# A change to a kernel

A Trainium2 kernel in raw Bass. Each change is traced through the code before it is run; then its result is given, and at the end why.

## The inputs

From the reference program:

~~~python
kernel_name = 'mk_seq_preln_d1_jaxref_r4_2c2511'
_drawn_inputs = setup_inputs
def setup_inputs(seed: int=0):
    np.random.seed(seed)
    _w = jnp.asarray
    def _L0_attn_setup():
        import jax, jax.numpy as jnp
        import numpy as np
        B, N, D = (4, 1024, 256)
        H, DH = (16, 64)
        EPS = 1e-06
        key = jax.random.key(seed)
        ks = jax.random.split(key, 6)
        s = 1.0 / np.sqrt(D)
        return {'x': jax.random.normal(ks[0], (B, N, D), dtype=jnp.float32), 'Wq': jax.random.normal(ks[1], (D, H * DH), dtype=jnp.float32) * s, 'Wk': jax.random.normal(ks[2], (D, H * DH), dtype=jnp.float32) * s, 'Wv': jax.random.normal(ks[3], (D, H * DH), dtype=jnp.float32) * s, 'Wo': jax.random.normal(ks[4], (H * DH, D), dtype=jnp.float32) * s, 'bo': jnp.zeros((D,), dtype=jnp.float32)}
    _L0_attn_in = _L0_attn_setup()
    def _L0_ffn_setup():
        import jax, jax.numpy as jnp
        import numpy as np
        import math
        BETA = 0.9
        THRESHOLD = 1.0
        NUM_STEPS = 5
        ALPHA = 2.0
        @jax.custom_vjp
        def spike_fn(u):
            return (u > 0).astype(u.dtype)
        def _spike_fwd(u):
            return (spike_fn(u), u)
        def _spike_bwd(u, g):
            s = jnp.pi / 2.0 * ALPHA * u
            return (g * (ALPHA / 2.0) / (1.0 + s * s),)
        spike_fn.defvjp(_spike_fwd, _spike_bwd)
        key = jax.random.key(seed)
        k1, k2, k3 = jax.random.split(key, 3)
        n_embd = 256
        x = jax.random.normal(k1, (4, 512, n_embd), dtype=jnp.float32)
        W_fc = jax.random.normal(k2, (4 * n_embd, n_embd), dtype=jnp.float32) / math.sqrt(n_embd)
        W_proj = jax.random.normal(k3, (n_embd, 4 * n_embd), dtype=jnp.float32) / math.sqrt(4 * n_embd)
        return {'x': x, 'W_fc': W_fc, 'W_proj': W_proj}
    _L0_ffn_in = _L0_ffn_setup()
    _d = {'L0_attn_x': _L0_attn_in['x'], 'L0_attn_Wq': _L0_attn_in['Wq'], 'L0_attn_Wk': _L0_attn_in['Wk'], 'L0_attn_Wv': _L0_attn_in['Wv'], 'L0_attn_Wo': _L0_attn_in['Wo'], 'L0_attn_bo': _L0_attn_in['bo'], 'L0_ffn_W_fc': _L0_ffn_in['W_fc'], 'L0_ffn_W_proj': _L0_ffn_in['W_proj']}
    _x0 = _d['L0_attn_x']
    _d['L0_attn_x'] = jax.random.normal(jax.random.fold_in(jax.random.key(seed), 1), (4, 2048, 256), dtype=_x0.dtype)
    del _x0
    return _d
def setup_inputs(seed=0):
    import zlib
    import numpy as np
    out = dict(_drawn_inputs(seed))
    spreads = {'L0_attn_bo': (0.0, 0.1)}
    factors = {'L0_attn_Wq': 3.478}
    for name, (base, spread) in spreads.items():
        noise = np.random.default_rng([zlib.crc32(name.encode()), seed]).standard_normal(out[name].shape)
        drawn = base * np.exp(spread * noise) if base else spread * noise
        out[name] = jnp.asarray(drawn.astype(out[name].dtype))
    for name, factor in factors.items():
        out[name] = (out[name] * factor).astype(out[name].dtype)
    return out
~~~

## The kernel

This version passes the check below. Parts that the changes do not touch are left out, as marked.

~~~python
from contextlib import ExitStack
import concourse.bass as bass
import numpy as np
from concourse import mybir
ACT = mybir.ActivationFunctionType
ALU = mybir.AluOpType
AX = mybir.AxisListType
F32 = mybir.dt.float32
F16 = mybir.dt.float16
P = 128
HI, LO = 0, 1
PRODUCTS = ((HI, HI), (HI, LO), (LO, HI))
# ... lines 13 to 15 left out
QK_SCALE = 16.0
FC_SCALE = 16.0
PROJ_SCALE = 256.0
QN_SCALE = 256.0
M_SCALE = 64.0
# ... lines 21 to 24 left out
        for _ in range(steps):
# ... lines 26 to 40 left out
def at(chunk, u):
    return chunk + u // 4, u % 4
def wait_past(eng, sem, count):
    if isinstance(count, int) and count <= 0:
        return
    eng.wait_ge(sem, count)
# ... lines 47 to 51 left out
def build(nc, x_in, Wq_in, Wk_in, Wv_in, Wo_in, bo_in, Wfc_in, Wproj_in, out):
    B, N, D = x_in.shape
    HD = Wq_in.shape[1]
    F = Wfc_in.shape[0]
    DH = 64
    H = HD // DH
    C2 = D // P
    PAIRS = HD // P
    FB = F // P
    TILES = B * N // P
    CHUNKS = TILES // 4
    BATCH_CHUNKS = CHUNKS // B
    HALF = 512
# ... lines 65 to 70 left out
    with ctx:
        def sb(name, shape, dt):
            return ctx.enter_context(nc.sbuf_tensor(name, shape, dt))
        def sem(name):
            return ctx.enter_context(nc.semaphore(name))
        def sems(name, n):
            return [sem(f"{name}{i}") for i in range(n)]
        wq = sb("wq", [P, 2, C2, HD], F16)
        wfcT = sb("wfcT", [P, 2, FB * C2, P], F16)
        wpT = sb("wpT", [P, 2, C2 * FB, P], F16)
        m_all = sb("m_all", [P, B * 2 * PAIRS * D], F16)
        stage = m_all[:, :].bitcast(F32).rearrange("p (w n) -> p w n", w=4)
        ks_all = sb("ks_all", [P, B * HD], F32)
        wnat = ks_all[:, :].bitcast(F16).rearrange("p (w h n) -> p w h n", w=2, h=2)
        qT = sb("qT", [P, 4, 2 * PAIRS, P], F16)
        kacc = qT[:, :, :, :].rearrange("p a b c -> p (a b c)").bitcast(F32).rearrange("p (b n) -> p b n", b=B)
        h = sb("h", [P, 2, 2, FB, HALF], F16)
# ... lines 88 to 95 stand in the diff
        kvT = h_f[:, :, :].rearrange("p a b -> p (a b)").rearrange("p (r j n) -> p r j n", r=2, j=PAIRS)
        h_r = sb("h_r", [P, 2, HALF], F32)
        feat = sb("feat", [P, 2, HD], F32)
        feat16 = sb("feat16", [P, 2, 2, HD], F16)
        xnat = sb("xnat", [P, 4, 2, D], F16)
        xT = sb("xT", [P, 4, 2 * C2, P], F16)
# ... lines 102 to 105 left out
        bo_all = sb("bo_all", [P, D], F32)
# ... lines 107 to 114 left out
        zsum = sb("zsum", [P, 2, H], F32)
        zeps = sb("zeps", [P, 2, H], F32)
        rz = sb("rz", [P, 2, H], F32)
        rk = sb("rk", [P, PAIRS], F32)
        rks = sb("rks", [P, B, PAIRS], F32)
        proj = ctx.enter_context(nc.psum_tensor("proj", [P, 2, HD], F32))
        acc = ctx.enter_context(nc.psum_tensor("acc", [P, 4, HALF], F32))
        consts_ready = sem("consts_ready")
        kvT_zeroed = sem("kvT_zeroed")
        w_loaded = {n: sem(f"w_loaded_{n}") for n in ("k", "fc", "proj", "q", "v", "o", "bo")}
        w_hi = sem("w_hi")
        w_split = sem("w_split")
        w_turned = sems("w_turned", 4)
        xa_loaded = sems("xa_loaded", 4)
        xnT_ready = sems("xnT_ready", 4)
        xnT_spilled = sems("xnT_spilled", 4)
        k_proj, k_neg, k_exp, k_elu = sem("k_proj"), sem("k_neg"), sem("k_exp"), sem("k_elu")
        k_hi, k_lo = sem("k_hi"), sem("k_lo")
# ... lines 133 to 141 stand in the diff
        q_proj, q_neg, q_exp, q_elu = sem("q_proj"), sem("q_neg"), sem("q_exp"), sem("q_elu")
        q_ks, q_z, q_zeps, q_rz = sem("q_ks"), sem("q_z"), sem("q_zeps"), sem("q_rz")
        q_norm, q_hi, q_lo = sem("q_norm"), sem("q_hi"), sem("q_lo")
        qT_ready = sems("qT_ready", 4)
        o_done, x_biased, x2_done = sem("o_done"), sem("x_biased"), sem("x2_done")
        xn2T_ready = sems("xn2T_ready", 4)
        f1_done, h_relu, h_sq, h_hi, h_lo = (sem(n) for n in ("f1_done", "h_relu", "h_sq", "h_hi", "h_lo"))
        f2_done = sem("f2_done")
        spike_steps = sem("spike_steps")
# ... lines 151 to 158 left out
        ln1, ln2 = LayerNorm("ln1"), LayerNorm("ln2")
        block = ctx.enter_context(nc.Block())
        def live(c, u=0):
            return not isinstance(c, int) or 0 <= 4 * c + u < TILES
        def rows(c, u):
            return bass.ds((4 * c + u) * P, P)
        def x2_at(c, u):
            return x2[:, bass.ds((c % 4) * (4 * D) + u * D, D)]
        def m_at(c, part, j):
# ... lines 168 to 173 stand in the diff
                body(first, b)
                end = first + BATCH_CHUNKS - (b == B - 1)
                with eng.Fori(first + 1, end) as c:
                    body(c, None)
            body(CHUNKS - 1, None)
            body(CHUNKS, None)
        def chunks(eng, body):
            for s in range(4):
                body(s, s % 2)
            with eng.Fori(0, (CHUNKS - 4) // 2) as i:
                body(2 * i + 4, 0)
# ... lines 185 to 202 stand in the diff
                wait_apart(sp, k_proj, 4 * c + u - 3, met)
                wait_apart(sp, xnT_spilled[u], 16 * c, met)
                sp.dma_start_transpose(xT[:, u, :, :], xnat[:, u, :, :].rearrange("p h d -> p (h d)")
                                       ).then_inc(xnT_ready[u], 16)
            def spill_xn(c, u):
                wait_apart(sp, xnT_ready[u], 16 * (c + 1), met)
                sp.dma_start(xT_spill[rows(c, u), :], xT[:, u, :, :].rearrange("p a b -> p (a b)")
                             ).then_inc(xnT_spilled[u], 16)
# ... lines 211 to 226 stand in the diff
                    if live(*at(c, u + 6)):
# ... lines 228 to 252 stand in the diff
            def load_xT(c, u):
                wait_apart(sp, q_proj, 4 * c + u - 3, met)
                sp.dma_start(xT[:, u, :, :].rearrange("p a b -> p (a b)"), xT_spill[rows(c, u), :]
                             ).then_inc(xT_loaded[u], 16)
            def load_x_b(c, u):
                wait_apart(sp, x2_done, 4 * c + u - 3, met)
# ... lines 259 to 278 left out
            def b_chunk(s, par):
                for t in range(4):
                    if live(*at(s, t - 5)):
                        c, u = at(s, t - 5)
                        turn_xn2(c, u, (par + (t - 5) // 4) % 2)
                    if live(*at(s, t + 3)):
                        load_xT(*at(s, t + 3))
                    if live(s, t):
                        load_x_b(s, t)
                    if live(*at(s, t - 15)):
# ... lines 289 to 295 stand in the diff
            with sp.Fori(0, (CHUNKS - 6) // 2) as i:
                b_chunk(2 * i + 4, 0)
                b_chunk(2 * i + 5, 1)
            for s in range(CHUNKS - 2, CHUNKS + 4):
                b_chunk(s, s % 2)
            for u in range(4):
                sp.wait_ge(out_stored[u], 16 * CHUNKS)
        @block.tensor
        def _(pe):
            def project(slot, u, w):
                for half in range(2):
                    n = 0
                    for c2 in range(C2):
                        for left, right in PRODUCTS:
                            n += 1
                            mm = pe.matmul(proj[:, slot, half * HALF:(half + 1) * HALF], xT[:, u, left * C2 + c2, :],
# ... lines 312 to 318 left out
            def g_tile(c, u, first):
                pe.wait_ge(k_lo, 4 * c + u + 1)
                for c2 in range(C2):
                    for half in range(2):
                        for n, (left, right) in enumerate(PRODUCTS):
                            mm = pe.matmul(acc[:, c2 * 2 + half, :], xnat[:, u, left, c2 * P:(c2 + 1) * P],
# ... lines 325 to 327 left out
            def a_chunk(c, b):
                for u in range(4):
                    if live(*at(c, u + 1)):
                        k_tile(*at(c, u + 1))
                    if live(*at(c, u - 1)):
                        first = b is not None and u == 1
                        if first:
                            wait_past(pe, g_copied, 4 * b)
                        g_tile(*at(c, u - 1), first)
# ... lines 337 to 350 stand in the diff
                elif kind == "kv":
                    for j in range(4 * i, 4 * i + 4):
                        for c2 in range(C2):
# ... lines 354 to 360 stand in the diff
                mm.then_inc(chain_full, 1)
            def q_tile(c, u):
                pe.wait_ge(xT_loaded[u], 16 * (c + 1))
                wait_past(pe, q_elu, 4 * c + u - 1)
                project(u % 2, u, wq).then_inc(q_proj, 1)
            def o_tile(c, u):
                pe.wait_ge(qT_ready[u], 16 * (c + 1))
                wait_past(pe, x2_done, 4 * c + u)
                n = 0
                for j in range(PAIRS):
                    for left, right in PRODUCTS:
                        n += 1
                        mm = pe.matmul(acc[:, 0, 0:D], qT[:, u, left * PAIRS + j, :], m_at(c, right, j),
                                       start=(n == 1), stop=(n == PAIRS * len(PRODUCTS)))
                mm.then_inc(o_done, 1)
            def f1_block(c, par, f):
# ... lines 377 to 381 left out
                for c2 in range(C2):
                    for left, right in PRODUCTS:
                        n += 1
                        mm = pe.matmul(acc[:, 2 + f % 2, :], wfcT[:, left, f * C2 + c2, :], xn2T[:, par, right * C2 + c2, :],
                                       start=(n == 1), stop=(n == C2 * len(PRODUCTS)))
                mm.then_inc(f1_done, 1)
# ... lines 388 to 441 stand in the diff
                act.wait_ge(ln.stats, 4 * c + u + 1)
                act.activation(logv[:, u:u + 1], mv[:, u, 1:2], ACT.Ln, bias=eps[:, :]).then_inc(ln.log, 1)
                act.wait_ge(ln.log, 4 * c + u + 1)
                act.activation(seed[:, u:u + 1], logv[:, u:u + 1], ACT.Exp, scale=-0.5).then_inc(ln.seed, 1)
            def xn_hi(ln, c, u):
                act.wait_ge(ln.norm, 4 * c + u + 1)
                act.activation(xnat[:, u, HI, :], xn[:, u % 2, :], ACT.Copy).then_inc(ln.hi, 1)
# ... lines 449 to 457 left out
            def k_hi_tile(c, u):
                act.wait_ge(k_elu, 4 * c + u + 1)
                wait_past(act, g_done, 4 * c + u - 1)
                act.activation(feat16[:, u % 2, HI, :], feat[:, u % 2, :], ACT.Copy).then_inc(k_hi, 1)
            def copy_g(b):
                act.wait_ge(g_done, 4 * BATCH_CHUNKS * (b + 1))
# ... lines 464 to 502 stand in the diff
                exp_part(u % 2, u, q_neg, q_exp, 4 * c + u + 1)
            def q_hi_tile(c, u):
                act.wait_ge(q_norm, 4 * c + u + 1)
# ... lines 506 to 508 left out
                act.activation(feat16[:, u % 2, HI, :], feat[:, u % 2, :], ACT.Copy).then_inc(q_hi, 1)
            def xn_hi_b(c, u):
                wait_past(act, xn2T_ready[u], 16 * c)
                xn_hi(ln2, c, u)
            def relu_block(c, f):
                act.wait_ge(f1_done, FB * c + f + 1)
                wait_past(act, h_sq, FB * c + f - 1)
                act.activation(h_r[:, f % 2, :], acc[:, 2 + f % 2, :], ACT.Relu,
                               scale=1.0 / FC_SCALE ** 2).then_inc(h_relu, 1)
            def h_hi_block(c, par, f):
                act.wait_ge(h_sq, FB * c + f + 1)
                wait_past(act, f2_done, 4 * (c - 1))
# ... lines 521 to 542 stand in the diff
            act.wait_ge(w_split, 16)
            chunks(act, b_chunk)
        @block.vector
        def _(dve):
            def ln_stats(ln, src, c, u):
                dve.bn_stats(bn6[:, u, :], src).then_inc(ln.bn, 1)
                wait_apart(dve, ln.bn, 4 * c + u + 1, (consts_ready, 3))
                dve.bn_aggr(mv[:, u, :], bn6[:, u, :]).then_inc(ln.stats, 1)
            def ln_steps(ln, src, c, u):
# ... lines 552 to 560 left out
                dve.tensor_scalar(r1, q, 1.5, r0, ALU.add, ALU.mult).then_inc(ln.newton, 1)
                yield
                dve.wait_ge(ln.newton, n + 3)
                dve.tensor_scalar(xn[:, u % 2, :], src, mv[:, u, 0:1], r1, ALU.subtract, ALU.mult).then_inc(ln.norm, 1)
            def xn_lo(ln, c, u):
                dve.wait_ge(ln.hi, 4 * c + u + 1)
                dve.tensor_tensor(xnat[:, u, LO, :], xn[:, u % 2, :], xnat[:, u, HI, :], ALU.subtract).then_inc(ln.lo, 1)
# ... lines 568 to 586 stand in the diff
            def norm_a(c, u):
                return ln_steps(ln1, x_t[:, u, :], c, u)
            def k_lo_tile(c, u):
                dve.wait_ge(k_hi, 4 * c + u + 1)
                dve.tensor_tensor(feat16[:, u % 2, LO, :], feat[:, u % 2, :], feat16[:, u % 2, HI, :],
# ... lines 592 to 672 stand in the diff
                    wait_past(dve, out_ready, 4 * c + u)
                    dve.tensor_scalar(spikes[:, :], y, level, None, ALU.is_gt).then_inc(spike_steps, 1)
                else:
                    dve.wait_ge(spike_steps, n)
                    dve.scalar_tensor_tensor(out=spikes[:, :], in0=y, scalar=level, in1=spikes[:, :],
                                             op0=ALU.is_gt, op1=ALU.add).then_inc(spike_steps, 1)
            def write_out(c, u):
                dve.wait_ge(spike_steps, 5 * (4 * c + u) + 5)
                wait_past(dve, out_stored[u], 16 * c)
                dve.scalar_tensor_tensor(out=out_t[:, u, :], in0=spikes[:, :], scalar=1.0 / len(THRESHOLDS),
                                         in1=x2_at(c, u), op0=ALU.mult, op1=ALU.add).then_inc(out_ready, 1)
            def q_steps(c, u):
                slot, n = u % 2, 4 * c + u
                heads = feat[:, slot, :].rearrange("p (h d) -> p h d", h=H)
                dve.wait_ge(q_exp, n + 1)
# ... lines 688 to 693 stand in the diff
                dve.tensor_reduce(zsum[:, slot, :], heads, AX.X, ALU.add).then_inc(q_z, 1)
                yield
                dve.wait_ge(q_z, n + 1)
                dve.tensor_scalar(zeps[:, slot, :], zsum[:, slot, :], Z_EPS * QK_SCALE ** 2, 1.0 / QN_SCALE,
                                  ALU.add, ALU.mult).then_inc(q_zeps, 1)
# ... lines 699 to 703 left out
            def residual(c, u):
                dve.wait_ge(o_done, 4 * c + u + 1)
                dve.wait_ge(x_biased, 4 * c + u + 1)
                dve.scalar_tensor_tensor(out=x2_at(c, u), in0=acc[:, 0, 0:D], scalar=1.0 / (QN_SCALE * M_SCALE),
                                         in1=x_t[:, u, :], op0=ALU.mult, op1=ALU.add).then_inc(x2_done, 1)
            def stats_b(c, u):
                wait_apart(dve, x2_done, 4 * c + u + 1, (consts_ready, 3))
                ln_stats(ln2, x2_at(c, u), c, u)
            def square_block(c, f):
                dve.wait_ge(h_relu, FB * c + f + 1)
                wait_past(dve, h_lo, FB * c + f - 3)
# ... lines 715 to 725 stand in the diff
                        write_out(*at(s, t - 14))
                    c, u = at(s, t - 4)
                    norm = ln_steps(ln2, x2_at(c, u), c, u) if live(c, u) else iter(())
                    c, quarter = at(s, t - 9)
                    for k in range(2):
                        next(norm, None)
                        if live(c, quarter):
                            square_block(c, 2 * quarter + k)
                    for _ in norm:
                        pass
                    if live(*at(s, t - 3)):
                        residual(*at(s, t - 3))
                    if live(*at(s, t - 4)):
                        xn_lo(ln2, *at(s, t - 4))
                    if live(*at(s, t - 3)):
                        stats_b(*at(s, t - 3))
# ... lines 742 to 746 left out
        def _(pool):
# ... lines 748 to 771 left out
            def b_chunk(s, par):
                for t in range(4):
                    if live(*at(s, t - 2)):
                        q_lo_tile(*at(s, t - 2))
                        bias_x(*at(s, t - 2))
                    if live(*at(s, t - 1)):
                        normalise_q(*at(s, t - 1))
                    c, quarter = at(s, t - 9)
                    if live(c, quarter):
                        h_lo_block(c, (par + (t - 9) // 4) % 2, 2 * quarter)
                        h_lo_block(c, (par + (t - 9) // 4) % 2, 2 * quarter + 1)
# ... lines 783 to 801 left out
~~~

## The check

Each version is built for the chip and then run in the instruction-level simulator with its race detector on. The run must end, and the outputs must be finite and agree with the reference within bounds. A version can fail by a data race, a semaphore race, a deadlock, NaN or inf, wrong values, a read of memory that it has not written, or a refusal by the build. The simulator fills memory that was never written with NaN and refuses most reads of bytes that still belong to an earlier tile.

## Change 1, to the kernel above

~~~diff
--- before.py
+++ after.py
@@ -88,8 +88,8 @@
         gT = h[:, :, :, :, :].rearrange("p a b c d -> p (a b c d)").bitcast(F32).rearrange(
             "p (b c n) -> p b c n", b=B, c=C2)
         x2 = sb("x2", [P, 16 * D], F32)
-        wv = x2[:, 0:C2 * HD].rearrange("p (c n) -> p c n", c=C2)
-        wo = x2[:, C2 * HD:C2 * HD + PAIRS * D].rearrange("p (j n) -> p j n", j=PAIRS)
+        wo = x2[:, 8 * D:8 * D + PAIRS * D].rearrange("p (j n) -> p j n", j=PAIRS)
+        wv = sb("wv", [P, C2, HD], F32)
         xn2T = sb("xn2T", [P, 2, 2 * C2, HALF], F16)
         wk = xn2T[:, :, :, :].rearrange("p a b c -> p (a b c)").rearrange("p (h c n) -> p h c n", h=2, c=C2)
         h_f = sb("h_f", [P, 4, HALF], F32)
@@ -133,9 +133,9 @@
         k_added = sem("k_added")
         g_done = sem("g_done")
         g_copied = sem("g_copied")
-        chain_full, chain_free = sem("chain_full"), sem("chain_free")
-        ks_copied, rk_ready, rks_ready = sem("ks_copied"), sem("rk_ready"), sem("rks_ready")
-        kvT_ready = sem("kvT_ready")
+        chain_full = sem("chain_full")
+        chain_free = sem("chain_free")
+        rks_ready = sem("rks_ready")
         m_hi = sem("m_hi")
         xT_loaded = sems("xT_loaded", 4)
         xb_loaded = sems("xb_loaded", 4)
@@ -168,6 +168,10 @@
             return m_all[:, bass.ds((c // BATCH_CHUNKS) * (2 * PAIRS * D) + (part * PAIRS + j) * D, D)]
         def ks_at(c):
             return ks_all[:, bass.ds((c // BATCH_CHUNKS) * HD, HD)]
+        def drains(c):
+            return isinstance(c, int) and c >= CHUNKS - 2
+        def y_at(c, u):
+            return acc[:, 1 - (u % 2 if drains(c) else 0), 0:D]
         def quads(eng, body):
             for b in range(B):
                 first = b * BATCH_CHUNKS
@@ -185,18 +189,53 @@
                 body(2 * i + 5, 1)
             for s in range(CHUNKS, CHUNKS + 4):
                 body(s, s % 2)
-        def chain_jobs(b):
-            return ([("ksum column", b, 0)] + [("kv", b, i) for i in range(2)],
-                    [("m", b, i) for i in range(PAIRS // 2)])
-        (kv0, m0), (kv1, m1), (kv2, m2), (kv3, m3) = (chain_jobs(b) for b in range(B))
-        CHAIN = [[("ksum", b, i) for b in range(B) for i in range(2)], kv0 + kv1, m0 + kv2 + m1, kv3 + m2 + m3]
-        JOBS = [j for part in CHAIN for j in part]
+        def kv_jobs(b):
+            return [("ksum column", b, 0)] + [("kv", b, i) for i in range(2)]
+        def m_jobs(b):
+            return [("m", b, i) for i in range(PAIRS // 2)]
+        CHAIN = {1: [("ksum", b, i) for b in range(B) for i in range(2)], 2: kv_jobs(0) + m_jobs(0)}
+        for b in range(1, B):
+            CHAIN[2 * b + 1], CHAIN[2 * b + 2] = kv_jobs(b), m_jobs(b)
+        JOBS = [job for part in CHAIN.values() for job in part]
+        def chain_part(s, t):
+            part = CHAIN.get(4 * s + t, []) if isinstance(s, int) else []
+            return [(JOBS.index(job), *job) for job in part]
+        def through(*job):
+            return JOBS.index(job) + 1
+        def chain_bank(n):
+            return acc[:, 1 + n % 3, :]
+        def flat(w, part):
+            return w[:, part, :, :].rearrange("p c n -> p (c n)")
+        SPLIT = [("k", QK_SCALE, 0, [flat(wk, part) for part in (HI, LO)]),
+                 ("fc", FC_SCALE, 1, [wnat[:, 0, part, :] for part in (HI, LO)]),
+                 ("proj", PROJ_SCALE, 2, [wnat[:, 1, part, :] for part in (HI, LO)]),
+                 ("q", QK_SCALE, 3, [flat(wq, part) for part in (HI, LO)])]
+        def split_of(b, i):
+            _, scale, place, parts = SPLIT[b]
+            piece = slice(i * HALF, (i + 1) * HALF)
+            return 4 * b + i, stage[:, place, piece], parts[HI][:, piece], parts[LO][:, piece], scale
         @block.sync
         def _(sp):
             met = (xa_loaded[0], 16)
             def load_x(c, u, loaded):
                 sp.dma_start(x_t[:, u, :], x_rows[rows(c, u), :]).then_inc(loaded[u], 16)
-            def load_weight(w, dst, src):
+            def load_piece(w, i):
+                blocks, half = slice(2 * i, 2 * i + 2), slice(i % 2 * HALF, (i % 2 + 1) * HALF)
+                if w == "fc":
+                    src = Wfc_in.rearrange("(f p) d -> p f d", p=P)[:, blocks, :]
+                elif w == "o":
+                    src = Wo_in.rearrange("(j p) d -> p j d", p=P)[:, blocks, :]
+                else:
+                    src = {"k": Wk_in, "q": Wq_in, "v": Wv_in, "proj": Wproj_in}[w][i // 2 * P:(i // 2 + 1) * P, half]
+                if w == "v":
+                    dst = wv[:, i // 2, half]
+                elif w == "o":
+                    dst = wo[:, blocks, :]
+                else:
+                    place = [name for name, *_ in SPLIT].index(w)
+                    dst = stage[:, place, i * HALF:(i + 1) * HALF]
+                    if w == "fc":
+                        dst = dst.rearrange("p (f d) -> p f d", f=2)
                 sp.dma_start(dst, src).then_inc(w_loaded[w], 16)
             def turn_xn(c, u):
                 wait_apart(sp, ln1.lo, 4 * c + u + 1, met)
@@ -211,16 +250,22 @@
             def load_x_a(c, u):
                 wait_apart(sp, ln1.norm, 4 * c + u - 3, met)
                 load_x(c, u, xa_loaded)
-            for u in range(4):
-                load_x(0, u, xa_loaded)
-            load_weight("k", stage[:, 0, :].rearrange("p (c n) -> p c n", c=C2), Wk_in.rearrange("(c p) n -> p c n", p=P))
+            load_x(0, 0, xa_loaded)
+            load_x(0, 1, xa_loaded)
+            for i in range(4):
+                load_piece("k", i)
+            load_x(0, 2, xa_loaded)
+            load_x(0, 3, xa_loaded)
             sp.wait_ge(*met)
             turn_xn(0, 0)
             for u in range(4, 6):
                 load_x_a(*at(0, u))
             turn_xn(0, 1)
             spill_xn(0, 0)
-            def a_chunk(c):
+            def turn_weight(w, part, dst):
+                sp.wait_ge(w_split, 8 + 4 * w)
+                sp.dma_start_transpose(dst[:, part, :, :], wnat[:, w, part, :]).then_inc(w_turned[2 * w + part], 16)
+            def a_chunk(c, loads=(), turns=()):
                 for u in range(4):
                     if live(*at(c, u + 2)):
                         turn_xn(*at(c, u + 2))
@@ -228,25 +273,20 @@
                         load_x_a(*at(c, u + 6))
                     if live(*at(c, u + 1)):
                         spill_xn(*at(c, u + 1))
-            def turn_weight(w, part, dst):
-                sp.wait_ge(w_split, 8 + 4 * w)
-                sp.dma_start_transpose(dst[:, part, :, :], wnat[:, w, part, :]).then_inc(w_turned[2 * w + part], 16)
+                    for w in loads:
+                        load_piece(w, u)
+                    if u < len(turns):
+                        turn_weight(*turns[u])
             a_chunk(0)
-            load_weight("fc", stage[:, 1, :].rearrange("p (f d) -> p f d", f=FB), Wfc_in.rearrange("(f p) d -> p f d", p=P))
-            load_weight("v", wv, Wv_in.rearrange("(c p) n -> p c n", p=P))
-            with sp.Fori(1, 5) as c:
+            a_chunk(1, loads=("fc", "v"))
+            with sp.Fori(2, 6) as c:
                 a_chunk(c)
-            load_weight("proj", stage[:, 2, :].rearrange("p (c f) -> p c f", c=C2), Wproj_in.rearrange("(c p) f -> p c f", p=P))
-            load_weight("o", wo, Wo_in.rearrange("(j p) d -> p j d", p=P))
-            for part in (HI, LO):
-                turn_weight(0, part, wfcT)
-            with sp.Fori(5, 9) as c:
+            a_chunk(6, loads=("proj", "o"), turns=[(0, part, wfcT) for part in (HI, LO)])
+            with sp.Fori(7, 10) as c:
                 a_chunk(c)
-            load_weight("q", stage[:, 3, :].rearrange("p (c n) -> p c n", c=C2), Wq_in.rearrange("(c p) n -> p c n", p=P))
-            load_weight("bo", bo_all[:, :], bo_in.partition_broadcast(P))
-            for part in (HI, LO):
-                turn_weight(1, part, wpT)
-            with sp.Fori(9, 14) as c:
+            a_chunk(10, loads=("q",), turns=[(1, part, wpT) for part in (HI, LO)])
+            sp.dma_start(bo_all[:, :], bo_in.partition_broadcast(P)).then_inc(w_loaded["bo"], 16)
+            with sp.Fori(11, 14) as c:
                 a_chunk(c)
             a_chunk(14)
             a_chunk(15)
@@ -289,7 +329,7 @@
                         store_out(*at(s, t - 15))
                     if live(*at(s, t - 2)):
                         if isinstance(s, int) and 4 * s + t - 2 == 0:
-                            sp.wait_ge(chain_full, len(CHAIN[0]))
+                            sp.wait_ge(chain_full, len(CHAIN[1]))
                         turn_q(*at(s, t - 2))
             for s in range(4):
                 b_chunk(s, s % 2)
@@ -337,14 +377,13 @@
             pe.wait_ge(w_split, 4)
             k_tile(0, 0)
             quads(pe, a_chunk)
-            def chain_job(n):
-                kind, b, i = JOBS[n]
-                bank = acc[:, n % 4, :]
-                wait_past(pe, chain_free, n - 3)
+            def chain_job(n, kind, b, i):
+                bank = chain_bank(n)
+                wait_past(pe, chain_free, n - 2)
                 if kind == "ksum":
                     mm = pe.matmul(bank, ones[:, :], kacc[:, b, i * HALF:(i + 1) * HALF], start=True, stop=True)
                 elif kind == "ksum column":
-                    pe.wait_ge(ks_copied, 2 * (b + 1))
+                    pe.wait_ge(chain_free, through("ksum", b, 1))
                     for j in range(PAIRS):
                         o = b * HD + j * P
                         mm = pe.transpose(bank[:, j:j + 1], ks_all[0:1, o:o + P], ones[0:1, 0:1])
@@ -354,7 +393,7 @@
                             mm = pe.matmul(bank[:, (j % 4) * P:(j % 4 + 1) * P], wv[:, c2, j * P:(j + 1) * P],
                                            gT[:, b, c2, j * P:(j + 1) * P], start=(c2 == 0), stop=(c2 == C2 - 1))
                 else:
-                    pe.wait_ge(kvT_ready, 2 * (b + 1))
+                    pe.wait_ge(chain_free, through("kv", b, 1))
                     for j in (2 * i, 2 * i + 1):
                         mm = pe.matmul(bank[:, (j % 2) * D:(j % 2 + 1) * D], kvT[:, b % 2, j, :], wo[:, j, :],
                                        start=True, stop=True)
@@ -388,54 +427,49 @@
             def f2_tile(c, par, u):
                 if u == 0:
                     pe.wait_ge(h_lo, FB * (c + 1))
-                wait_past(pe, spike_steps, 5 * (4 * c + u))
+                wait_past(pe, spike_steps, 5 * (4 * c + u - drains(c)))
                 n = 0
                 for f in range(FB):
                     for left, right in PRODUCTS:
                         n += 1
-                        mm = pe.matmul(acc[:, 1, 0:D], h[:, par, left, f, u * P:(u + 1) * P], wpT[:, right, f::FB, :],
+                        mm = pe.matmul(y_at(c, u), h[:, par, left, f, u * P:(u + 1) * P], wpT[:, right, f::FB, :],
                                        start=(n == 1), stop=(n == FB * len(PRODUCTS)))
                 mm.then_inc(f2_done, 1)
             def b_chunk(s, par):
                 for t in range(4):
                     if live(s, t):
                         q_tile(s, t)
+                    for job in chain_part(s, t):
+                        if job[0] == 0:
+                            pe.wait_ge(k_added, TILES + 1)
+                            pe.wait_ge(g_copied, 4 * B)
+                            pe.wait_ge(consts_ready, 2)
+                            pe.wait_ge(w_loaded["v"], 64)
+                            pe.wait_ge(w_loaded["o"], 64)
+                        chain_job(*job)
                     c, quarter = at(s, t - 9)
                     if live(c, quarter):
+                        if isinstance(c, int) and 4 * c + quarter == 0:
+                            pe.wait_ge(chain_free, len(JOBS))
+                            pe.wait_ge(m_hi, B * PAIRS)
+                            for i in range(4):
+                                pe.wait_ge(w_turned[i], 16)
                         f1_block(c, (par + (t - 9) // 4) % 2, 2 * quarter)
                         f1_block(c, (par + (t - 9) // 4) % 2, 2 * quarter + 1)
-                    if live(*at(s, t - 3)):
-                        o_tile(*at(s, t - 3))
+                    c, u = at(s, t - 3)
+                    if live(c, u):
+                        if isinstance(c, int) and 4 * c + u == 0:
+                            pe.wait_ge(chain_free, through("m", 0, PAIRS // 2 - 1))
+                            pe.wait_ge(m_hi, PAIRS)
+                        o_tile(c, u)
                     c, u = at(s, t - 13)
                     if live(c, u):
+                        if isinstance(c, int) and (c, u) == (CHUNKS - 2, 0):
+                            pe.wait_ge(x2_done, TILES)
                         f2_tile(c, (par + (t - 13) // 4) % 2, u)
-            done = 0
             pe.wait_ge(w_split, 16)
             pe.wait_ge(k_elu, TILES)
-            q_tile(0, 0)
-            q_tile(0, 1)
-            pe.wait_ge(k_added, TILES + 1)
-            pe.wait_ge(g_copied, 4 * B)
-            pe.wait_ge(consts_ready, 3)
-            pe.wait_ge(w_loaded["v"], 16)
-            pe.wait_ge(w_loaded["o"], 16)
-            for part, tile_after in ((0, None), (1, 2), (2, 3), (3, None)):
-                for _job in CHAIN[part]:
-                    chain_job(done)
-                    done += 1
-                if tile_after is not None:
-                    q_tile(0, tile_after)
-            pe.wait_ge(chain_free, len(JOBS))
-            for i in range(4):
-                pe.wait_ge(w_turned[i], 16)
-            o_tile(0, 0)
-            for s in range(1, 4):
-                b_chunk(s, s % 2)
-            with pe.Fori(0, (CHUNKS - 4) // 2) as i:
-                b_chunk(2 * i + 4, 0)
-                b_chunk(2 * i + 5, 1)
-            for s in range(CHUNKS, CHUNKS + 4):
-                b_chunk(s, s % 2)
+            chunks(pe, b_chunk)
         @block.scalar
         def _(act):
             def seed_rstd(ln, c, u):
@@ -464,39 +498,45 @@
                 for bank in range(4):
                     act.activation(gT[:, b, bank // 2, bank % 2 * HALF:(bank % 2 + 1) * HALF], acc[:, bank, :],
                                    ACT.Copy).then_inc(g_copied, 1)
+            def split_hi(b, i):
+                n, src, hi, _, scale = split_of(b, i)
+                act.wait_ge(w_loaded[SPLIT[b][0]], 16 * (i + 1))
+                act.activation(hi, src, ACT.Copy, scale=scale).then_inc(w_hi, 1)
             def xn_hi_a(c, u):
                 wait_past(act, g_done, 4 * c + u - 3)
                 xn_hi(ln1, c, u)
             def a_chunk(c, b):
                 for u in range(4):
-                    if live(*at(c, u + 2)):
-                        seed_rstd(ln1, *at(c, u + 2))
                     if live(*at(c, u - 1)):
                         k_hi_tile(*at(c, u - 1))
+                    if live(*at(c, u + 2)):
+                        xn_hi_a(*at(c, u + 2))
                     if live(c, u):
                         k_exp_tile(c, u)
+                    if live(*at(c, u + 3)):
+                        seed_rstd(ln1, *at(c, u + 3))
+                    if b:
+                        split_hi(b, u)
                     if b and u == 1:
                         copy_g(b - 1)
-                    if live(*at(c, u + 2)):
-                        xn_hi_a(*at(c, u + 2))
             nc.scalar.add_instruction(mybir.InstLoadActFuncSet(
                 act_func_set_id=EXP_LN_SET, name=nc.get_next_instruction_name(), engine=mybir.EngineType.Activation))
             act.wait_ge(consts_ready, 3)
             for u in range(2):
                 seed_rstd(ln1, 0, u)
-            xn_hi_a(0, 0)
-            xn_hi_a(0, 1)
+                xn_hi_a(0, u)
+            for i in range(4):
+                split_hi(0, i)
+            seed_rstd(ln1, 0, 2)
             quads(act, a_chunk)
             copy_g(B - 1)
-            def m_hi_jobs(part):
-                first = sum(len(p) for p in CHAIN[:part])
-                for n, (kind, b, i) in enumerate(CHAIN[part], first):
-                    if kind == "m":
-                        act.wait_ge(chain_full, n + 1)
-                        act.wait_ge(rks_ready, b + 1)
-                        for j in (2 * i, 2 * i + 1):
-                            act.activation(m_at(b * BATCH_CHUNKS, HI, j), acc[:, n % 4, (j % 2) * D:(j % 2 + 1) * D],
-                                           ACT.Copy, scale=rks[:, b, j:j + 1]).then_inc(m_hi, 1)
+            def m_hi_job(n, kind, b, i):
+                if kind == "m":
+                    act.wait_ge(chain_full, n + 1)
+                    act.wait_ge(rks_ready, b + 1)
+                    for j in (2 * i, 2 * i + 1):
+                        act.activation(m_at(b * BATCH_CHUNKS, HI, j), chain_bank(n)[:, (j % 2) * D:(j % 2 + 1) * D],
+                                       ACT.Copy, scale=rks[:, b, j:j + 1]).then_inc(m_hi, 1)
             def q_exp_tile(c, u):
                 act.wait_ge(q_proj, 4 * c + u + 1)
                 wait_past(act, q_lo, 4 * c + u - 1)
@@ -521,22 +561,22 @@
                 act.activation(h[:, par, HI, f, :], h_f[:, f % 4, :], ACT.Copy).then_inc(h_hi, 1)
             def b_chunk(s, par):
                 for t in range(4):
-                    if isinstance(s, int) and s == 0 and t >= 2:
-                        m_hi_jobs(t)
                     if live(*at(s, t - 4)):
                         seed_rstd(ln2, *at(s, t - 4))
                     if live(s, t):
                         q_exp_tile(s, t)
+                    for job in chain_part(s, t):
+                        m_hi_job(*job)
                     c, quarter = at(s, t - 9)
                     if live(c, quarter):
                         relu_block(c, 2 * quarter)
                         relu_block(c, 2 * quarter + 1)
                         h_hi_block(c, (par + (t - 9) // 4) % 2, 2 * quarter)
                         h_hi_block(c, (par + (t - 9) // 4) % 2, 2 * quarter + 1)
+                    if live(*at(s, t - 4)):
+                        xn_hi_b(*at(s, t - 4))
                     if live(*at(s, t - 1)):
                         q_hi_tile(*at(s, t - 1))
-                    if live(*at(s, t - 4)):
-                        xn_hi_b(*at(s, t - 4))
             act.wait_ge(g_done, TILES)
             act.wait_ge(k_lo, TILES)
             act.wait_ge(k_added, TILES + 1)
@@ -568,19 +608,11 @@
             def elu_plus_one(slot, u):
                 return dve.scalar_tensor_tensor(out=feat[:, u % 2, :], in0=proj[:, slot, :], scalar=QK_SCALE,
                                                 in1=feat[:, u % 2, :], op0=ALU.add, op1=ALU.max)
-            split = [0]
-            def split_piece(hi, lo, src, scale):
-                dve.tensor_scalar(hi, src, scale, None, ALU.mult).then_inc(w_hi, 1)
-                split[0] += 1
-                dve.wait_ge(w_hi, split[0])
+            def split_lo(b, i):
+                n, src, hi, lo, scale = split_of(b, i)
+                dve.wait_ge(w_hi, n + 1)
                 dve.scalar_tensor_tensor(out=lo, in0=src, scalar=scale, in1=hi, op0=ALU.mult,
                                          op1=ALU.subtract).then_inc(w_split, 1)
-            flat_k = [wk[:, part, :, :].rearrange("p c n -> p (c n)") for part in (HI, LO)]
-            flat_q = [wq[:, part, :, :].rearrange("p c n -> p (c n)") for part in (HI, LO)]
-            SPLIT = [None,
-                     ("fc", FC_SCALE, 1, [wnat[:, 0, part, :] for part in (HI, LO)]),
-                     ("proj", PROJ_SCALE, 2, [wnat[:, 1, part, :] for part in (HI, LO)]),
-                     ("q", QK_SCALE, 3, flat_q)]
             def stats_a(c, u):
                 wait_apart(dve, xa_loaded[u], 16 * (c + 1), (consts_ready, 3))
                 ln_stats(ln1, x_t[:, u, :], c, u)
@@ -592,81 +624,63 @@
                                   ALU.subtract).then_inc(k_lo, 1)
             def a_chunk(c, b):
                 for u in range(4):
-                    norm = norm_a(*at(c, u + 2)) if live(*at(c, u + 2)) else iter(())
-                    next(norm, None)
+                    if live(*at(c, u + 2)):
+                        for _ in norm_a(*at(c, u + 2)):
+                            pass
+                    if live(*at(c, u + 3)):
+                        stats_a(*at(c, u + 3))
                     if live(*at(c, u - 1)):
                         k_lo_tile(*at(c, u - 1))
-                    next(norm, None)
-                    if b:
-                        name, scale, place, parts = SPLIT[b]
-                        piece = slice(u * HALF, (u + 1) * HALF)
-                        if u == 0:
-                            dve.wait_ge(w_loaded[name], 16)
-                        split_piece(parts[HI][:, piece], parts[LO][:, piece], stage[:, place, piece], scale)
-                    for _ in norm:
-                        pass
+                    if live(*at(c, u + 2)):
+                        xn_lo(ln1, *at(c, u + 2))
                     if live(c, u):
                         dve.wait_ge(k_exp, 4 * c + u + 1)
                         elu_plus_one(u % 2, u).then_inc(k_elu, 1)
-                    if live(*at(c, u + 2)):
-                        xn_lo(ln1, *at(c, u + 2))
-                    if live(*at(c, u + 3)):
-                        stats_a(*at(c, u + 3))
+                    if b:
+                        split_lo(b, u)
             dve.memset(ln16[:, :], float(np.log(QK_SCALE))).then_inc(consts_ready, 1)
             dve.memset(eps[:, :], LN_EPS).then_inc(consts_ready, 1)
             dve.memset(ones[:, :], 1.0).then_inc(consts_ready, 1)
             dve.wait_ge(consts_ready, 3)
-            for u in range(3):
+            for u in range(2):
                 stats_a(0, u)
             for u in range(2):
                 for _ in norm_a(0, u):
                     pass
-            xn_lo(ln1, 0, 0)
-            xn_lo(ln1, 0, 1)
-            dve.wait_ge(w_loaded["k"], 16)
+                xn_lo(ln1, 0, u)
             for i in range(4):
-                piece = slice(i * HALF, (i + 1) * HALF)
-                split_piece(flat_k[HI][:, piece], flat_k[LO][:, piece], stage[:, 0, piece], QK_SCALE)
+                split_lo(0, i)
+            stats_a(0, 2)
             quads(dve, a_chunk)
-            def chain_reads(part):
-                first = sum(len(p) for p in CHAIN[:part])
-                for n, (kind, b, i) in enumerate(CHAIN[part], first):
-                    bank = acc[:, n % 4, :]
-                    dve.wait_ge(chain_full, n + 1)
-                    if kind == "ksum":
-                        o = b * HD + i * HALF
-                        dve.tensor_copy(ks_all[:, o:o + HALF], bank).then_inc(ks_copied, 1)
-                        dve.wait_ge(ks_copied, 2 * b + i + 1)
-                        dve.nop().then_inc(chain_free, 1)
-                    elif kind == "ksum column":
-                        dve.reciprocal(rk[:, :], bank[:, 0:PAIRS]).then_inc(rk_ready, 1)
-                        dve.wait_ge(rk_ready, b + 1)
-                        dve.tensor_scalar(rks[:, b, :], rk[:, :], M_SCALE, None, ALU.mult).then_inc(rks_ready, 1)
-                        dve.wait_ge(rks_ready, b + 1)
-                        dve.nop().then_inc(chain_free, 1)
-                    elif kind == "kv":
-                        if i == 0 and b >= 2:
-                            last_m = max(k for k, j in enumerate(JOBS) if j[:2] == ("m", b - 2))
-                            dve.wait_ge(chain_full, last_m + 1)
-                        src = bank.rearrange("p (j n) -> p j n", j=4)
-                        for head in range(2):
-                            own = slice(head * DH, (head + 1) * DH)
-                            cp = dve.tensor_copy(kvT[own, b % 2, 4 * i:4 * i + 4, own], src[own, :, own])
-                            if head:
-                                cp.then_inc(kvT_ready, 1)
-                        dve.wait_ge(kvT_ready, 2 * b + i + 1)
-                        dve.nop().then_inc(chain_free, 1)
-                    else:
-                        dve.wait_ge(m_hi, PAIRS * b + 2 * i + 2)
-                        dve.wait_ge(rks_ready, b + 1)
-                        for j in (2 * i, 2 * i + 1):
-                            lo = dve.scalar_tensor_tensor(
-                                out=m_at(b * BATCH_CHUNKS, LO, j), in0=bank[:, (j % 2) * D:(j % 2 + 1) * D],
-                                scalar=rks[:, b, j:j + 1], in1=m_at(b * BATCH_CHUNKS, HI, j), op0=ALU.mult, op1=ALU.subtract)
-                        lo.then_inc(chain_free, 1)
+            def chain_read(n, kind, b, i):
+                bank = chain_bank(n)
+                dve.wait_ge(chain_full, n + 1)
+                if kind == "ksum":
+                    o = b * HD + i * HALF
+                    dve.tensor_copy(ks_all[:, o:o + HALF], bank).then_inc(chain_free, 1)
+                elif kind == "ksum column":
+                    dve.reciprocal(rk[:, :], bank[:, 0:PAIRS]).then_inc(chain_free, 1)
+                    dve.wait_ge(chain_free, n + 1)
+                    dve.tensor_scalar(rks[:, b, :], rk[:, :], M_SCALE, None, ALU.mult).then_inc(rks_ready, 1)
+                elif kind == "kv":
+                    if i == 0 and b >= 2:
+                        dve.wait_ge(chain_full, through("m", b - 2, PAIRS // 2 - 1))
+                    src = bank.rearrange("p (j n) -> p j n", j=4)
+                    for head in range(2):
+                        own = slice(head * DH, (head + 1) * DH)
+                        copied = dve.tensor_copy(kvT[own, b % 2, 4 * i:4 * i + 4, own], src[own, :, own])
+                    copied.then_inc(chain_free, 1)
+                else:
+                    dve.wait_ge(m_hi, PAIRS * b + 2 * i + 2)
+                    dve.wait_ge(rks_ready, b + 1)
+                    for j in (2 * i, 2 * i + 1):
+                        lo = dve.scalar_tensor_tensor(
+                            out=m_at(b * BATCH_CHUNKS, LO, j), in0=bank[:, (j % 2) * D:(j % 2 + 1) * D],
+                            scalar=rks[:, b, j:j + 1], in1=m_at(b * BATCH_CHUNKS, HI, j), op0=ALU.mult, op1=ALU.subtract)
+                    lo.then_inc(chain_free, 1)
             def spike_step(c, u, k):
                 n = 5 * (4 * c + u) + k
-                y = acc[:, 1, 0:D]
+                y = y_at(c, u)
                 level = THRESHOLDS[k] * PROJ_SCALE
                 if k == 0:
                     dve.wait_ge(f2_done, 4 * c + u + 1)
@@ -688,6 +702,10 @@
                 elu_plus_one(slot, u).then_inc(q_elu, 1)
                 yield
                 dve.wait_ge(q_elu, n + 1)
+                if isinstance(c, int) and n == 0:
+                    dve.wait_ge(chain_free, through("ksum", 0, 1))
+                if isinstance(c, int) and n == 1:
+                    dve.wait_ge(chain_free, through("ksum", B - 1, 1))
                 dve.tensor_tensor(feat[:, slot, :], feat[:, slot, :], ks_at(c), ALU.mult).then_inc(q_ks, 1)
                 yield
                 dve.wait_ge(q_ks, n + 1)
@@ -715,11 +733,12 @@
                 dve.tensor_tensor(h_f[:, f % 4, :], acc[:, 2 + f % 2, :], h_r[:, f % 2, :], ALU.mult).then_inc(h_sq, 1)
             def b_chunk(s, par):
                 for t in range(4):
-                    if isinstance(s, int) and s == 0:
-                        chain_reads(t)
+                    jobs = chain_part(s, t)
                     q = q_steps(*at(s, t - 1)) if live(*at(s, t - 1)) else iter(())
                     for k in range(5):
                         next(q, None)
+                        for job in jobs[2 * k:2 * k + 2]:
+                            chain_read(*job)
                         if live(*at(s, t - 14)):
                             spike_step(*at(s, t - 14), k)
                     if live(*at(s, t - 14)):
~~~

### Trace

1. Hunks in order.
 - `wv` leaves `x2` for its own buffer; `wo` stays at columns 2048 to 4095 of `x2`.
 - `kvT_ready`, `ks_copied` and `rk_ready` go.
 - `drains` and `y_at` are new: bank of `acc` for f2 output.
 - `CHAIN` becomes a dict by step; `chain_bank` uses banks 1 to 3; `SPLIT` covers k, fc, proj and q.
 - SP loads weights in pieces and places loads and turns in `a_chunk`.
 - PE runs the chain inside `b_chunk`, with a changed `consts_ready` wait and a changed `spike_steps` wait.
 - ACT takes the hi halves of the split, reorders `a_chunk`, and does `m_hi_job` by step.
 - DVE does `split_lo`, `chain_read`, `y_at` in `spike_step`, and `chain_free` waits in `q_steps`.

2. Constants: D=256, HD=1024, PAIRS=8, C2=2, FB=8, TILES=64, CHUNKS=16, BATCH_CHUNKS=4. `wv` adds 2*1024*4 = 8 KiB per partition. The printed large buffers sum to about 189 KiB with it. Several tiles are left out, so the exact total cannot be formed.

3. Does `x2` overwrite `wo` too early? `x2_at` reaches column 2048 at chunk 2, tile 8, whose `residual` is at step 11. The m jobs of batch 3 are part 8 of `CHAIN`. `residual` waits `o_done` 9, and o_tile(2,0) follows those m matmuls on PE, where the Trainium skill says matmuls complete in program order. Closed by `dve.wait_ge(o_done, 4 * c + u + 1)`.

4. Chain numbering: ksum 0-7; batch 0: column 8, kv 9-10, m 11-14; batch 1: 15-21; batch 2: 22-28; batch 3: 29-35; 36 jobs in all. Job n reuses the bank of n-3 and waits `chain_free` >= n-2, which is job n-3's read. For m jobs ACT also reads the bank, but DVE waits `m_hi` `PAIRS * b + 2 * i + 2` before its own read frees it.

5. Could the removed waits expose `rk`? Column 15 rewrites `rk` after the m reads of batch 0, each behind `dve.wait_ge(rks_ready, b + 1)`. `kvT` slot b%2 is rewritten for b=2 only after `chain_full` reaches through("m",0,3)=15. Both are ordered.

6. `pe.wait_ge(consts_ready, 2)`: `ones` is the third memset, so 2 does not cover it. Is `ones` read unwritten? PE has already passed `pe.wait_ge(k_elu, TILES)`; those increments come from DVE instructions after `dve.wait_ge(consts_ready, 3)`. The order is carried by that chain, so the weak wait is harmless.

7. Deadlock at the chain steps. Step 1: DVE issues `elu_plus_one`, then reads ksum 0 and 1, and only at k=1 waits `chain_free` 2; already issued. Tile 1 at step 2 waits 8, all read in step 1 at k=0..3. Step 2: PE job 11 waits `chain_free` 11, which DVE gives at k=0 and k=1 (jobs 8, 9, 10). DVE's job 11 waits `m_hi` 2; ACT reaches it after q_exp_tile(0,2), which needs `q_lo` 1 from Pool's first act of step 2, fed by `q_hi` at ACT step 1. No cycle. Step 4: `seed_rstd(ln2,0,0)` needs DVE step 3 only. No cycle.

8. Aliases. `kacc` in `qT`: SP waits `chain_full` 8 before the first turn. `gT` in `h` and `kvT` in `h_f`: first rewritten after f1_block(0,0), which waits `chain_free` 36. Bank 1 to 3 use by the chain ends there too. These are closed by `pe.wait_ge(chain_free, len(JOBS))`. Whether the writes over `wnat` in `ks_all` follow the turning DMAs depends on lines left out.

9. Weight pieces: the increment for piece i is waited by `16 * (i + 1)` on a shared semaphore with four DMAs in flight (`split_hi`). The skill warns that two DMAs in flight sharing one semaphore can reach a count early. Is piece 0 certain at 16? The four k loads are issued back to back on SP, and each adds 16 as engines finish, so counts 16, 32 and 48 can in principle be met by mixed increments. This is a possible fault by the chip's rules; whether the detector treats DMAs of one queue as ordered is not shown. It is carried forward as a second candidate.

10. `y_at` in the loop: c is not an int or is below 14, so bank 1. In the drain, c = 14 and 15, the bank is `1 - (u % 2)`: u=0 gives bank 1, u=1 bank 0, u=2 bank 1, u=3 bank 0. Is bank 0 free? At (14,0) PE waits `x2_done` 64, so every `residual` read is done. Fine.

11. `f2_tile` waits `5 * (4 * c + u - drains(c))`. Tile 57 (14,1), bank 0: waits 280, nothing else there. Tile 58 (14,2), bank 1: waits 285, tiles up to 56 read; previous user is tile 56. Correct. Tile 60 (15,0), bank 1: waits 295, covering tile 58. Correct.

12. The first drained tile is 56 (14,0), bank 1. The previous user of bank 1 is tile 55 (13,3), since `drains(13)` is false and its bank is 1. Tile 56 waits 5*(56-1)=275, which is the end of tile 54's five steps. Tile 55's f2 itself already waited 5*55=275, so this wait adds nothing. Does another wait cover tile 55's reads, `spike_steps` 276 to 280?
 - `x2_done` 64: residual of tile 63 is DVE step 66; spikes of tile 55 are step 69. Not covered.
 - `h_lo` 8*15=120: last square of chunk 14 is in DVE step 68, before step 69. Not covered.
 - f1_block(15, 0) and (15, 1) precede it on PE at step 69. Their waits are left out, but the bank reuse for block 121 needs block 119's square, again step 68. Tile 63's `xn2T` needs DVE step 67.
 Nothing printed orders them.

13. So PE's `start` matmul for tile 56 into `acc[:, 1, 0:D]` is unordered with DVE's `spike_step(13, 3, k)` reading the same bytes after `f2_done` 56. PE only has two f1 blocks between the two f2 tiles. The skill says a TensorE write and VectorE read on one bank and quadrant at once is a collision.

14. Ranking: the missing order at tile 56 holds on every run of the program, with the 275 count as its deciding number; the shared weight-load counts are a semaphore question met earlier but dependent on how queue order is treated. The forecast is a data race on PSUM bank 1 at the switch into the drain.

Verdict before the run: it fails with a data race (chance of passing: 10 in 100).

### Result

The version failed with a semaphore race.

~~~text
SemaphoreRace: Activation (I-5290) waits for semaphore $102 w_loaded_k >= 16, which can be met by SP (I-54) (incremented it to 16) and also by SP (I-57) (incremented it to 64): on hardware the wait may pass after either.
~~~

## Trying a fix

Step 9 found this: Activation's `split_hi` wait `w_loaded_k` >= 16 can follow SP's I-54 (to 16) or I-57 (to 64). `fc`, `proj` and `q` are waited for in the same form; here each piece gets its own semaphore. The patch also mends step 12's separate bank-1 gap through `y_at`.

~~~diff
--- before.py
+++ after.py
@@ -122,5 +122,6 @@
         consts_ready = sem("consts_ready")
         kvT_zeroed = sem("kvT_zeroed")
-        w_loaded = {n: sem(f"w_loaded_{n}") for n in ("k", "fc", "proj", "q", "v", "o", "bo")}
+        w_loaded = {n: sem(f"w_loaded_{n}") for n in ("v", "o", "bo")}
+        piece_loaded = {n: sems(f"piece_loaded_{n}", 4) for n in ("k", "fc", "proj", "q")}
         w_hi = sem("w_hi")
         w_split = sem("w_split")
@@ -172,5 +173,5 @@
             return isinstance(c, int) and c >= CHUNKS - 2
         def y_at(c, u):
-            return acc[:, 1 - (u % 2 if drains(c) else 0), 0:D]
+            return acc[:, u % 2 if drains(c) else 1, 0:D]
         def quads(eng, body):
             for b in range(B):
@@ -237,5 +238,6 @@
                     if w == "fc":
                         dst = dst.rearrange("p (f d) -> p f d", f=2)
-                sp.dma_start(dst, src).then_inc(w_loaded[w], 16)
+                loaded = piece_loaded[w][i] if w in piece_loaded else w_loaded[w]
+                sp.dma_start(dst, src).then_inc(loaded, 16)
             def turn_xn(c, u):
                 wait_apart(sp, ln1.lo, 4 * c + u + 1, met)
@@ -501,5 +503,5 @@
             def split_hi(b, i):
                 n, src, hi, _, scale = split_of(b, i)
-                act.wait_ge(w_loaded[SPLIT[b][0]], 16 * (i + 1))
+                act.wait_ge(piece_loaded[SPLIT[b][0]][i], 16)
                 act.activation(hi, src, ACT.Copy, scale=scale).then_inc(w_hi, 1)
             def xn_hi_a(c, u):
~~~

Each split piece now has one DMA on its semaphore, so 16 has one meaning; `v` and `o` still wait for all 64. Tile 56 takes bank 0 behind `x2_done` 64, and tile 57 takes bank 1 behind `spike_steps` 280, which covers tile 55. Twelve more semaphores should fit. Left-out lines, notably the order of `wnat` turns before `ks_all` writes, remain the main risk, smaller than the faults closed. Chance of passing: 80 in 100.

The patched version passed the check.

The run confirms that one semaphore per split piece removes the reported race, though the patched version was not run on a chip. The piecewise overlap stays, at the price of twelve more semaphores. `v` and `o` needed no edit, since PE waits for their full 64. No run tested the `y_at` hunk alone, so its need and its effect are not proven by a run; its order rests on the printed waits.

## Why change 1 failed

For a wait for at least a count, an uncounted increment that can meet the count in place of a counted one is safe only when ordered after that wait or after the counted increments. The later pieces were ordered after neither, since SP issues the four k loads back to back, with no wait between them. On hardware ACT could therefore split a k piece that had not fully landed. Before the change each weight was one DMA on its own semaphore, so its wait for 16 was a full count.

The trace in hindsight. Step 9 found the place and the rule, then left it open with "whether the detector treats DMAs of one queue as ordered is not shown", and step 14 ranked it second. The message settles that doubt: the detector does not take the completions of the k loads as ordered. The chip's rule, which step 9 itself gives, did not depend on the detector. The loop `for i in range(4):` over `load_piece("k", i)`, set against `16 * (i + 1)`, was enough for the verdict, and it is met at the start of the kernel.

The bank question arises only at tile 56. It holds on a recount, but no run shows it: a wait for 275 leaves tile 55's spike steps 276 to 280 uncovered by any printed wait. The patched version puts tile 56 in bank 0, behind `x2_done` 64, and tile 57 in bank 1, behind 5*(57-1) = 280.

Step 5 is also loose: the m jobs read `rks`, not `rk`. `rk` is read only by the `tensor_scalar` that makes `rks`, and DVE's later `rks_ready` wait covers it.

To carry over. When one load is cut into several DMAs on one semaphore, check every wait for a partial count: with the pieces in flight together, a partial count does not prove that a given piece has landed; the full sum, or one semaphore per piece, does.
